# A change to a kernel

A Trainium2 kernel in raw Bass. Each change is traced through the code before it is run; then its result is given, and at the end why.

## The inputs

The reference program's inputs, by name, type and shape:

~~~text
x: float32 [32, 64, 128]
ctx_1024: float32 [32, 64, 128]
mask_Bx1x1xS2_bk0: bool [32, 1, 1, 64]
L0_attn_W_qkv: float32 [128, 384]
L0_attn_b_qkv: float32 [384]
L0_attn_W_proj: float32 [128, 128]
L0_attn_b_proj: float32 [128]
L0_xattn_Wq: float32 [128, 128]
L0_xattn_bq: float32 [128]
L0_xattn_Wk: float32 [128, 128]
L0_xattn_bk: float32 [128]
L0_xattn_Wv: float32 [128, 128]
L0_xattn_bv: float32 [128]
L0_xattn_Wo: float32 [128, 128]
L0_xattn_bo: float32 [128]
L0_ffn_gate_w: float32 [128, 4]
L0_ffn_gate_b: float32 [4]
L0_ffn_sw1: float32 [2, 128, 512]
L0_ffn_sb1: float32 [2, 512]
L0_ffn_sw2: float32 [2, 512, 128]
L0_ffn_sb2: float32 [2, 128]
L0_ffn_rw1: float32 [4, 128, 512]
L0_ffn_rb1: float32 [4, 512]
L0_ffn_rw2: float32 [4, 512, 128]
L0_ffn_rb2: float32 [4, 128]
L1_attn_Wq: float32 [128, 128]
L1_attn_bq: float32 [128]
L1_attn_Wk: float32 [128, 128]
L1_attn_bk: float32 [128]
L1_attn_Wv: float32 [128, 128]
L1_attn_bv: float32 [128]
L1_attn_Wo: float32 [128, 128]
L1_attn_bo: float32 [128]
L1_xattn_Wq: float32 [128, 128]
L1_xattn_Wk: float32 [128, 128]
L1_xattn_Wv: float32 [128, 128]
L1_xattn_Wo: float32 [128, 128]
L1_xattn_rel_bias: float32 [16, 32]
L1_ffn_Wr: float32 [8, 128]
L1_ffn_W1: float32 [8, 128, 512]
L1_ffn_b1: float32 [8, 512]
L1_ffn_W2: float32 [8, 512, 128]
L1_ffn_b2: float32 [8, 128]
~~~

## The kernel

This version passes the check below. Parts that the changes do not touch are left out, as marked.

~~~python
from contextlib import ExitStack
import concourse.bass as bass
import numpy as np
from concourse import mybir
ALU = mybir.AluOpType
ACT = mybir.ActivationFunctionType
AX = mybir.AxisListType
F32 = mybir.dt.float32
F32R = mybir.dt.float32r
BF16 = mybir.dt.bfloat16
B, S, D, H = 32, 64, 128, 16
HD = D // H
P = 128
BT = P // S
T = B * S // P
CH = 4
NCH = T // CH
N = CH * P
F = 512
FB = F // P
NS, NE = 2, 4
NR1 = 8
BUCKETS = 32
EPS = 1e-5
NEG = -1e30
PAIRS = T // 2
H_BUFS = 4
LAG = 3
def _columns(widths):
    at, out = 0, {}
    for name, width in widths:
        out[name] = slice(at, at + width)
        at += width
    return out, at
PACK_A, WIDTH_A = _columns([
    ("wq_lin", D), ("wkv_lin", 2 * D), ("bkv_lin", 2 * D), ("bq_lin", 1),
    ("ident", P), ("head_mask", H), ("block_mask", D), ("B_wo", D), ("B_bo", D), ("B_bv", 1)])
PACK_B, WIDTH_B = _columns([
# ... lines 39 to 47 left out
EXPERT_COLS = 2 * F
W_COLS = (NS + NE + 1) * EXPERT_COLS
W_CHUNK = W_COLS // PAIRS
def w1_block(expert, f):
    at = expert * EXPERT_COLS + f * P
    return slice(at, at + P)
def w2_block(expert, f):
    at = expert * EXPERT_COLS + F + f * P
    return slice(at, at + P)
def after(engine, semaphore, count):
    if not isinstance(count, int) or count > 0:
        engine.wait_ge(semaphore, count)
def sweep(engine, layers, tiles, depth, stages):
    def step(n, k, kk):
        for behind, stage in stages:
            if 0 <= kk - behind < tiles:
                stage(layers[n], k - behind, (kk - behind) % 2)
            elif kk - behind < 0 and n > 0:
                stage(layers[n - 1], tiles + kk - behind, (kk - behind) % 2)
    peeled = depth + 2 - depth % 2
    for n in range(len(layers)):
        for k in range(peeled):
            step(n, k, k)
        with engine.Fori(0, (tiles - peeled) // 2) as i:
            step(n, 2 * i + peeled, peeled)
            step(n, 2 * i + (peeled + 1), peeled + 1)
    for k in range(tiles, tiles + depth):
        step(len(layers) - 1, k, k)
class Layer:
    def __init__(self, name, a, n, own, causal, rope, scale):
        self.name, self.a, self.n, self.own, self.causal, self.rope, self.scale = name, a, n, own, causal, rope, scale
        self.bias = name in "BD"
    def u(self, t):
        return t + self.a * T
    def w(self, t):
        return t + self.n * T
class Ffn:
    def __init__(self, f, n, groups, b1, b2, func, first_block, first_group, h_banks):
        self.f, self.n, self.func, self.b1, self.b2, self.h_banks = f, n, func, b1, b2, h_banks
        self.blocks = [(g, e, i) for g, es in enumerate(groups) for e in es for i in range(FB)]
        self.nb, self.ng = len(self.blocks), len(groups)
        self.last = {max(j for j, b in enumerate(self.blocks) if b[0] == g): g for g in range(self.ng)}
        self.first = {min(j for j, b in enumerate(self.blocks) if b[0] == g): g for g in range(self.ng)}
        self.first_block, self.first_group = first_block, first_group
    def block(self, c, j):
        return c * self.nb + (self.first_block + j + 1)
    def half(self, c, j):
        return c * (self.nb // 2) + ((self.first_block + j) // 2 + 1)
    def group(self, c, g):
        return c * self.ng + (self.first_group + g + 1)
    def group_before(self, c, g):
        if g >= 2:
            return self.group(c, g - 2)
        return self.group(c, max(x for x in range(self.ng) if x % 2 == g % 2) - self.ng)
    def at_gate(self, c, j):
        return isinstance(c, int) and c == 0 and j == min(4, self.nb - 1)
    def w(self, c):
        return CH * c + self.n * T
    def chunks(self, engine, slot):
        furthest = LAG + 5
        peeled = -(-furthest // self.nb)
        def run(c, j, static):
            def at(behind):
                back, jj = 0, j - behind
                while jj < 0:
                    back, jj = back + 1, jj + self.nb
                if static and not 0 <= c - back < NCH:
                    return None
                return c - back, jj
            slot(at)
        for c in range(peeled):
            for j in range(self.nb):
                run(c, j, True)
        with engine.Fori(peeled, NCH) as c:
            for j in range(self.nb):
                run(c, j, False)
        for j in range(furthest + 1):
            run(NCH + j // self.nb, j % self.nb, True)
def build(nc, x, xT_in, ctxT_in, pack_a, pack_b, w_experts, key_mask, out):
    with ExitStack() as ctx:
        def sb(name, shape, dt=F32):
            return ctx.enter_context(nc.sbuf_tensor(name, shape, dt))
        def bank(name, banks=1):
            return ctx.enter_context(nc.psum_tensor(name, [P, 512 * banks], F32))
        def sem(name):
            return ctx.enter_context(nc.semaphore(name))
# ... lines 134 to 178 left out
        var_eps = sb("var_eps", [P, CH, 1])
        rstd = sb("rstd", [P, CH, 1])
        x_hi = sb("x_hi", [P, T * P], F32R)
        x_lo = sb("x_lo", [P, T * P], F32R)
        h = probsT[:].rearrange("p i (j a) b -> p (i j) (a b)", j=2)
        h_hi = sb("h_hi", [P, H_BUFS, N], F32R)
        h_lo = sb("h_lo", [P, H_BUFS, N], F32R)
        yT = probs[:, 0, :, :].rearrange("p (i a) b -> p i (a b)", i=2)
        logitsT = k_heads[0:NR1, 0, :, :, :].rearrange("p b h s -> p (b h s)")
        gates = {n: sb(n, [P, T, NR1]) for n in ("g_shifted", "g_exp", "g_probs", "g_rank", "g_weights")}
        g_max = sb("g_max", [P, T])
        g_sum = sb("g_sum", [P, T])
        g_inv = sb("g_inv", [P, T])
        g_above, g_equal, g_tied, g_before = (
            shifted[:, i * H // 4:(i + 1) * H // 4, :].rearrange("p a (b e j) -> p (a b) e j", e=NE, j=NE)
            for i in range(4))
        ps_scores = bank("ps_scores", 2)
        ps_probsT = bank("ps_probsT", 2)
        ps_qk = bank("ps_qk")
        ps_tr = bank("ps_tr")
        ps_vo = bank("ps_vo")
        ps_y = bank("ps_y")
        scores0, scores1 = ps_scores[:, 0:512], ps_scores[:, 512:1024]
        h_bank = [ps_probsT[:, 0:512], ps_probsT[:, 512:1024], ps_qk[:]]
        y_bank = [ps_tr[:], scores1]
        t_bank = [ps_vo[:], scores0]
        def names(*which):
            return [sem(f"s_{n}") for n in which]
        s_pa, s_pb, s_x_in, s_mask_in, s_out = names("pa", "pb", "x_in", "mask_in", "out")
        s_w_in, s_x_stage, s_kv_stage = ([sem(f"s_{n}{i}") for i in range(2)] for n in ("w_in", "x_stage", "kv_stage"))
        s_bias_mm, s_bo_mm, s_bo, s_bo_D_mm, s_prep, s_half, s_ones, s_rel_bias = names(
            "bias_mm", "bo_mm", "bo", "bo_D_mm", "prep", "half", "ones", "rel_bias")
        s_w_hi, s_w_split, s_lin_proj, s_lin_q, s_lin_kv, s_lin_exp, s_lin_phi = names(
            "w_hi", "w_split", "lin_proj", "lin_q", "lin_kv", "lin_exp", "lin_phi")
        s_lin_state, s_lin_masked, s_lin_out, s_lin_den, s_lin_inv, s_lin_norm, s_lin_res = names(
            "lin_state", "lin_masked", "lin_out", "lin_den", "lin_inv", "lin_norm", "lin_res")
        s_qk_mm, s_qk, s_rope_mul, s_rope, s_k_heads, s_v_mm, s_v_heads = names(
            "qk_mm", "qk", "rope_mul", "rope", "k_heads", "v_mm", "v_heads")
        s_scores, s_max, s_shifted, s_exp, s_sum_inv = names("scores", "max", "shifted", "exp", "sum_inv")
        s_probsT_mm, s_probsT, s_attn_mm, s_attnT, s_proj, s_res = names(
            "probsT_mm", "probsT", "attn_mm", "attnT", "proj", "res")
        s_stats, s_mean, s_var, s_rstd, s_x, s_keep, s_xT_mm, s_xT = names(
            "stats", "mean", "var", "rstd", "x", "keep", "xT_mm", "xT")
        s_x_hi, s_x_lo, s_mm1, s_h, s_h_hi, s_h_lo_even, s_h_lo_odd, s_mm2 = names(
            "x_hi", "x_lo", "mm1", "h", "h_hi", "h_lo_even", "h_lo_odd", "mm2")
        s_yT, s_y_mm, s_mix = names("yT", "y_mm", "mix")
        s_gate_mm, s_gate_row, s_gate_tr, s_gate, s_gate_exp = names(
            "gate_mm", "gate_row", "gate_tr", "gate", "gate_exp")
        def A(name, rows=P):
            return pa[0:rows, PACK_A[name]]
        def W(name, rows=P):
            return pb[0:rows, PACK_B[name]]
        def weight(lay, name):
            name = f"{lay.name}_{name}"
            return A(name) if name in PACK_A else W(name)
        def tile(a, t, tiles=1):
            return a[:, bass.ds(t * P * tiles, P * tiles)]
        def landed(t, p):
            return 8 * (t - p) + 16
        ident = A("ident")
        GATE_STEPS = [11, 5]
        lin = None
        layer_B = Layer("B", 0, 1, False, True, False, HD ** -0.5)
        layer_D = Layer("D", 1, 3, True, True, True, HD ** -0.5)
        layer_E = Layer("E", 2, 4, False, False, False, 1.0)
        ffn_C = Ffn(0, 2, [[0, 1], [2], [3], [4], [5]], "C_b1", "C_b2", ACT.Relu, 0, 0, 3)
        ffn_F = Ffn(1, 5, [[6]], "F_b1", "F_b2", ACT.Gelu, NCH * ffn_C.nb, NCH * ffn_C.ng, 2)
        TURN, STATS, NORM, TURN_X = LAG + 1, LAG + 2, LAG + 3, LAG + 5
        block = ctx.enter_context(nc.Block())
        @block.sync
        def _(sp):
            def load_pair(t, p):
                after(sp, s_lin_proj, t - 1)
                sp.dma_start(x_stage[:, p, :], tile(xT_in, t, 2)).then_inc(s_x_stage[p], 16)
            def load_weights(t, p):
                after(sp, s_w_split, t - 1)
                sp.dma_start(w_raw[:, p, :], w_experts[:, bass.ds(t * W_CHUNK, W_CHUNK)]).then_inc(s_w_in[p], 16)
            sp.dma_start(pa[:], pack_a).then_inc(s_pa, 16)
            load_pair(0, 0)
            load_pair(1, 1)
            sp.dma_start(x_nat[:], x.rearrange("(t p) d -> p t d", p=P)).then_inc(s_x_in, 16)
            load_weights(0, 0)
            load_weights(1, 1)
            sp.dma_start(pb[:], pack_b).then_inc(s_pb, 16)
            sp.dma_start(mask_in, key_mask).then_inc(s_mask_in, 16)
            for t in range(2, PAIRS):
                load_pair(t, t % 2)
                load_weights(t, t % 2)
            for c in range(NCH):
                sp.wait_ge(s_x, ffn_F.w(c) + CH)
                sp.dma_start(out.rearrange("(t p) d -> p t d", p=P)[:, c * CH:(c + 1) * CH, :],
                             x_nat[:, c * CH:(c + 1) * CH, :]).then_inc(s_out, 16)
            sp.wait_ge(s_out, 16 * NCH)
        @block.tensor
        def _(pe):
            def prepare_B():
                pe.matmul(ps_y[:, 0:D], A("B_bv").broadcast_to([P, P]), A("B_wo"), start=True, stop=True)\
                  .then_inc(s_bo_mm, 1)
                pe.wait_ge(s_bo, 1)
            def prepare_DE():
                pe.wait_ge(s_pb, 16)
                pe.wait_ge(s_lin_norm, PAIRS)
                pe.matmul(ps_y[:, 0:D], W("D_bv").broadcast_to([P, P]), W("D_wo"), start=True, stop=True)\
                  .then_inc(s_bo_D_mm, 1)
                pe.wait_ge(s_lin_masked, PAIRS)
                for k in range(S):
                    for b in range(BT):
                        mm = pe.matmul(ps_scores[b * S:(b + 1) * S, k * H:(k + 1) * H],
                                       W("buckets", BUCKETS)[:, S - 1 - k:2 * S - 1 - k], W("rel_bias", BUCKETS),
                                       start=True, stop=True)
                mm.then_inc(s_bias_mm, 1)
            def lin_proj(_, t, p):
                pe.wait_ge(s_x_stage[p], landed(t, p))
                after(pe, s_lin_q, t)
                pe.matmul(ps_qk[:, 0:2 * P], A("wq_lin"), x_stage[:, p, :], start=True, stop=True)
                after(pe, s_lin_kv, t)
                for i in range(2):
                    mm = pe.matmul(ps_vo[:, i * 2 * D:(i + 1) * 2 * D], x_stage[:, p, i * P:(i + 1) * P],
                                   A("wkv_lin"), start=True, stop=True)
                mm.then_inc(s_lin_proj, 1)
            def lin_state(_, t, p):
                pe.wait_ge(s_lin_phi, t + 1)
                after(pe, s_lin_masked, t)
                for i in range(2):
                    for b in range(BT):
                        rows = slice(b * S, (b + 1) * S)
                        mm = pe.matmul(ps_scores[:, b * 512 + i * (D + 1):b * 512 + (i + 1) * (D + 1)],
                                       phi[rows, p, (2 + i) * P:(3 + i) * P], v_ones[rows, p, i, :],
                                       start=True, stop=True)
                mm.then_inc(s_lin_state, 1)
            def lin_out(_, t, p):
                pe.wait_ge(s_lin_masked, t + 1)
                after(pe, s_lin_norm, t)
                for i in range(2):
                    for b in range(BT):
                        mm = pe.matmul(ps_y[b * S:(b + 1) * S, i * (D + H):(i + 1) * (D + H)],
                                       phi[:, p, i * P + b * S:i * P + (b + 1) * S], kv_masked[:, p, i, b, :],
                                       start=True, stop=True)
                mm.then_inc(s_lin_out, 1)
            def lin_turn(_, t, p):
                pe.wait_ge(s_x, 2 * t + 2)
                after(pe, s_xT, 2 * t)
                for i in range(2):
                    mm = pe.transpose(ps_tr[:, i * P:(i + 1) * P], x_new[:, 2 * p + i, :], ident)
                mm.then_inc(s_xT_mm, 2)
            def project_qk(lay, t, p):
                u = lay.u(t)
                if lay is layer_B:
                    pe.wait_ge(s_lin_q, PAIRS)
                if lay is layer_D:
                    pe.wait_ge(s_h, NCH * ffn_C.nb)
                after(pe, s_qk, u)
                pe.wait_ge(s_kv_stage[p], 2 * landed(u, p))
                pe.wait_ge(s_xT, lay.w(t) - (T - 1))
                tokens = kv_stage[:, p, :, 0, :]
                def project(name, i, source):
                    return pe.matmul(ps_qk[:, i * P:(i + 1) * P], weight(lay, name), source, start=True, stop=True)
                mm = project("wq", 0, tile(xT, t))
                mm = project("wk", 1, tokens)
                if lay.rope:
                    project("wq_turned", 2, tile(xT, t))
                    mm = project("wk_turned", 3, tokens)
                mm.then_inc(s_qk_mm, 1)
            def project_v(lay, t, p):
                u = lay.u(t)
                if lay is layer_B:
                    pe.wait_ge(s_lin_kv, PAIRS)
                if lay is layer_D:
                    pe.wait_ge(s_mix, NCH * ffn_C.ng)
                after(pe, s_attnT, u - 1)
                for b in range(BT):
                    mm = pe.matmul(ps_vo[:, b * D:(b + 1) * D], kv_stage[:, p, b, :, :], weight(lay, "wv"),
                                   start=True, stop=True)
                mm.then_inc(s_v_mm, 1)
            def project_out(lay, t, p):
                u = lay.u(t)
                pe.wait_ge(s_attnT, u + 1)
                if lay is layer_B:
                    pe.wait_ge(s_prep, 1)
                after(pe, s_res, u)
                pe.matmul(ps_y[:, 0:D], attnT[:, p, :], weight(lay, "wo"), start=True, stop=True)\
                  .then_inc(s_proj, 1)
            def scores(lay, t, p):
                u = lay.u(t)
                if lay is layer_B:
                    pe.wait_ge(s_rel_bias, 1)
                if lay is layer_D:
                    pe.wait_ge(s_yT, NCH * ffn_C.ng)
                pe.wait_ge(s_k_heads, u + 1)
                after(pe, s_shifted, u)
                for half in range(2):
                    cols = slice(half * 512, (half + 1) * 512)
                    whole = ps_scores[:, cols].rearrange("p (h k) -> p h k", k=S)
                    some = slice(half * H // 2, (half + 1) * H // 2)
                    if lay.causal:
                        pe.matmul(whole, id16[:], causal[:].unsqueeze(1).broadcast_to([P, H // 2, S]),
                                  start=True, stop=False, skip_group_check=True)
                    else:
                        pe.matmul(whole, select[:], key_neg[:, t, :].unsqueeze(1).broadcast_to([BT, H // 2, S]),
                                  start=True, stop=False, skip_group_check=True)
                        pe.matmul(ps_scores[:, cols], ident, rel_bias[:, some, :],
                                  start=False, stop=False, skip_group_check=True)
                    for b in range(BT):
                        mm = pe.matmul(ps_scores[b * S:(b + 1) * S, cols], qk[:, p, b * S:(b + 1) * S],
                                       k_heads[:, p, b, some, :], start=False, stop=True, skip_group_check=True)
                mm.then_inc(s_scores, 1)
            def turn_probs(lay, t, p):
                u = lay.u(t)
                pe.wait_ge(s_exp, u + 1)
                for half in range(2):
                    after(pe, s_probsT, 2 * u - 1 + half)
                    for pair in range(half * H // 4, (half + 1) * H // 4):
                        mm = pe.transpose(ps_probsT[:, pair * P:(pair + 1) * P],
                                          probs[:, p, 2 * pair:2 * pair + 2, :], ident)
                    mm.then_inc(s_probsT_mm, 1)
            def attend(lay, t, p):
                u = lay.u(t)
                if isinstance(t, int) and t == T - 1 and lay is not layer_D:
                    pe.wait_ge(s_v_heads, u + 1)
                else:
                    pe.wait_ge(s_v_heads, u + 2)
                pe.wait_ge(s_probsT, 2 * u + 2)
                for b in range(BT):
                    for odd in range(2):
                        for strip in range(4):
                            rows = slice(32 * strip, 32 * strip + 32)
                            pe.matmul(ps_vo[rows, 2 * D + b * S:2 * D + (b + 1) * S], v_heads[:, p, b, odd, rows],
                                      probsT[:, p, 2 * strip + odd, b * S:(b + 1) * S],
                                      start=(odd == 0), stop=(odd == 1), skip_group_check=True)
                for odd in range(2):
                    for strip in range(4):
                        rows = slice(32 * strip, 32 * strip + 32)
                        mm = pe.matmul(ps_vo[rows, 3 * D:4 * D], W("value_mask")[:, odd * D:odd * D + 32],
                                       probsT[:, p, 2 * strip + odd, :],
                                       start=(odd == 0), stop=(odd == 1), skip_group_check=True)
                mm.then_inc(s_attn_mm, 1)
            def turn_x(lay, t, p):
                w = lay.w(t)
                pe.wait_ge(s_x, w + 1)
                pe.wait_ge(s_xT, w)
                if lay is layer_D:
                    pe.wait_ge(s_yT, NCH * ffn_C.ng)
                pe.transpose(ps_tr[:, 0:P], x_new[:, p, :], ident).then_inc(s_xT_mm, 1)
            def gate(ffn, name, experts):
                for c in range(NCH):
                    pe.wait_ge(s_xT, ffn.w(c) - T + CH)
                    if c == 0 and ffn.f:
                        pe.wait_ge(s_res, 3 * T)
                        pe.wait_ge(s_attnT, 3 * T)
                    elif c == 0:
                        pe.wait_ge(s_res, T)
                        pe.wait_ge(s_attnT, T)
                    after(pe, s_gate_row, ffn.f * NCH + c - 1)
                    pe.matmul((ps_y, ps_vo)[c % 2][0:experts, :], W(name), xT[:, c * N:(c + 1) * N],
                              start=True, stop=True).then_inc(s_gate_mm, 1)
                pe.wait_ge(s_gate_row, (ffn.f + 1) * NCH)
                for t in range(T):
                    mm = pe.transpose(ps_y[:, t * experts:(t + 1) * experts], logitsT[0:experts, t * P:(t + 1) * P],
                                      ident[0:experts, 0:experts])
                mm.then_inc(s_gate_tr, 1)
            def feed_forward(ffn, gate_name, experts):
                pe.wait_ge(s_w_split, PAIRS)
                pe.wait_ge(s_probsT, 2 * (T if ffn.f == 0 else 3 * T))
                pe.wait_ge(s_qk, T if ffn.f == 0 else 3 * T)
                def slot(at):
                    if (now := at(0)) is not None:
                        c, j = now
                        g, e, i = ffn.blocks[j]
                        pe.wait_ge(s_x_lo, c + (ffn.f * NCH + 1))
                        after(pe, s_h, ffn.block(c, j) - ffn.h_banks)
                        for n, (w, v) in enumerate(((w_hi, x_hi), (w_hi, x_lo), (w_lo, x_hi))):
                            mm = pe.matmul(h_bank[j % ffn.h_banks], w[:, w1_block(e, i)], v[:, bass.ds(c * N, N)],
                                           start=(n == 0), stop=(n == 2))
                        mm.then_inc(s_mm1, 1)
                        if ffn.at_gate(c, j):
                            gate(ffn, gate_name, experts)
                    if (then := at(LAG)) is not None:
                        c, j = then
                        g, e, i = ffn.blocks[j]
                        pe.wait_ge(s_h_lo_odd if j % 2 else s_h_lo_even, ffn.half(c, j))
                        pe.wait_ge(s_h_hi, ffn.block(c, j))
                        if j in ffn.first:
                            after(pe, s_yT, ffn.group_before(c, g))
                            if ffn.first_group + g < 2 and isinstance(c, int) and c == 0:
                                pe.wait_ge(s_xT, ffn.n * T)
                                pe.wait_ge(s_shifted, T)
                            if ffn.f and isinstance(c, int) and c == 0:
                                pe.wait_ge(s_xT, ffn.n * T)
                        for n, (w, v) in enumerate(((w_hi, h_hi), (w_hi, h_lo), (w_lo, h_hi))):
                            mm = pe.matmul(y_bank[g % 2], w[:, w2_block(e, i)], v[:, j % H_BUFS, :],
                                           start=(j in ffn.first and n == 0), stop=(j in ffn.last and n == 2))
                        mm.then_inc(s_mm2, 1)
                    if (then := at(TURN)) is not None and then[1] in ffn.last:
                        c, g = then[0], ffn.last[then[1]]
                        pe.wait_ge(s_yT, ffn.group(c, g))
                        after(pe, s_mix, ffn.group_before(c, g))
                        if isinstance(c, int) and c == 0:
                            pe.wait_ge(s_gate_row, (ffn.f + 1) * NCH)
                            pe.wait_ge(s_shifted, T if ffn.f == 0 else 3 * T)
                        for t in range(CH):
                            mm = pe.transpose(t_bank[g % 2][:, t * P:(t + 1) * P],
                                              yT[:, g % 2, t * P:(t + 1) * P], ident)
                        mm.then_inc(s_y_mm, 1)
                    if ffn.f == 0 and (then := at(TURN_X)) is not None and then[1] == ffn.nb - 1:
                        c = then[0]
                        pe.wait_ge(s_x, ffn.w(c) + CH)
                        pe.wait_ge(s_xT, ffn.w(c))
                        pe.wait_ge(s_gate, GATE_STEPS[0])
                        for t in range(CH):
                            mm = pe.transpose(ps_y[:, t * P:(t + 1) * P], x_new[:, t, :], ident)
                        mm.then_inc(s_xT_mm, CH)
                ffn.chunks(pe, slot)
            pe.wait_ge(s_pa, 16)
            prepare_B()
            sweep(pe, [lin], PAIRS, 3, [(0, lin_proj), (1, lin_state), (3, lin_turn), (2, lin_out)])
            prepare_DE()
            attention = [(1, project_qk), (2, project_v), (4, project_out), (2, scores), (3, turn_probs),
                         (3, attend), (4, turn_x)]
            sweep(pe, [layer_B], T, 4, attention)
            feed_forward(ffn_C, "C_gate", NE)
            sweep(pe, [layer_D, layer_E], T, 4, attention)
            feed_forward(ffn_F, "F_gate", NR1)
        @block.scalar
        def _(act):
            def lin_q(_, t, p):
                act.wait_ge(s_lin_proj, t + 1)
                act.activation(z[:, p, 0:2 * P], ps_qk[:, 0:2 * P], ACT.Identity, bias=A("bq_lin"))\
                   .then_inc(s_lin_q, 1)
            def lin_exp(_, t, p):
                act.wait_ge(s_lin_q, t + 1)
                act.wait_ge(s_lin_kv, t + 1)
                after(act, s_lin_phi, t - 1)
                act.activation(r_z[:, p, :], z[:, p, :], ACT.Relu)
                act.activation(e_z[:, p, :], z[:, p, :], ACT.Exp).then_inc(s_lin_exp, 1)
            def round_weights(_, t, p):
                act.wait_ge(s_w_in[p], landed(t, p))
                act.copy(w_hi[:, bass.ds(t * W_CHUNK, W_CHUNK)], w_raw[:, p, :]).then_inc(s_w_hi, 1)
            def lin_turn(_, t, p):
                act.wait_ge(s_xT_mm, 2 * t + 2)
                act.copy(tile(xT, t, 2), ps_tr[:, 0:2 * P]).then_inc(s_xT, 2)
            def load_tokens(lay, t, p):
                if lay.own:
                    act.wait_ge(s_xT, lay.w(t) - (T - 1))
                after(act, s_v_mm, lay.u(t) - 1)
                source = xT if lay.own else ctxT_in
                for copy in range(2):
                    act.dma_start(kv_stage[:, p, :, copy, :], tile(source, t).rearrange("p (b s) -> p b s", b=BT))\
                      .then_inc(s_kv_stage[p], 16)
            def take_qk(lay, t, p):
                u = lay.u(t)
                if lay is layer_B:
                    act.wait_ge(s_pb, 16)
                act.wait_ge(s_qk_mm, u + 1)
                if lay.rope:
                    after(act, s_rope_mul, t - 1)
                    for i, b in enumerate(("bq", "bk", "bq_turned", "bk_turned")):
                        last = act.activation(qk_raw[:, p, i * P:(i + 1) * P], ps_qk[:, i * P:(i + 1) * P],
                                              ACT.Identity, bias=weight(lay, b))
                else:
                    after(act, s_scores, u - 1)
                    after(act, s_k_heads, u - 1)
                    if lay.bias:
                        act.activation(qk[:, p, 0:P], ps_qk[:, 0:P], ACT.Identity, bias=weight(lay, "bq"))
                        last = act.activation(qk[:, p, P:2 * P], ps_qk[:, P:2 * P], ACT.Identity,
                                              bias=weight(lay, "bk"))
                    else:
                        last = act.copy(qk[:, p, :], ps_qk[:, 0:2 * P])
                last.then_inc(s_qk, 1)
            def take_probsT(lay, t, p):
                u = lay.u(t)
                after(act, s_attn_mm, u - 1)
                for half in range(2):
                    act.wait_ge(s_probsT_mm, 2 * u + 1 + half)
                    act.copy(probsT[:, p, half * H // 4:(half + 1) * H // 4, :],
                             ps_probsT[:, half * 512:(half + 1) * 512]).then_inc(s_probsT, 1)
            def exponentiate(lay, t, p):
                u = lay.u(t)
                act.wait_ge(s_shifted, u + 1)
                after(act, s_probsT_mm, 2 * u - 2)
                act.activation(probs[:, p, :, :], shifted[:], ACT.Exp, scale=lay.scale).then_inc(s_exp, 1)
            def take_xT(lay, t, p):
                act.wait_ge(s_xT_mm, lay.w(t) + 1)
                act.copy(tile(xT, t), ps_tr[:, 0:P]).then_inc(s_xT, 1)
            def gate(ffn, experts):
                for c in range(NCH):
                    act.wait_ge(s_gate_mm, ffn.f * NCH + c + 1)
                    dst, src = logitsT[0:experts, c * N:(c + 1) * N], (ps_y, ps_vo)[c % 2][0:experts, :]
                    if ffn.f == 0:
                        last = act.activation(dst, src, ACT.Identity, bias=W("C_gate_bias", experts))
                    else:
                        last = act.copy(dst, src)
                    last.then_inc(s_gate_row, 1)
                for c in range(1, NCH):
                    round_x(ffn, c)
                act.wait_ge(s_gate, GATE_STEPS[0] * ffn.f + 2)
                act.activation(gates["g_exp"][:, :, 0:experts], gates["g_shifted"][:, :, 0:experts], ACT.Exp)\
                   .then_inc(s_gate_exp, 1)
            def round_x(ffn, c):
                act.wait_ge(s_xT, ffn.w(c) - T + CH)
                act.copy(x_hi[:, c * N:(c + 1) * N], xT[:, c * N:(c + 1) * N]).then_inc(s_x_hi, 1)
            def feed_forward(ffn, experts):
                round_x(ffn, 0)
                act.wait_ge(s_attn_mm, T if ffn.f == 0 else 3 * T)
                def slot(at):
                    if (now := at(0)) is not None:
                        c, j = now
                        act.wait_ge(s_mm1, ffn.block(c, j))
                        after(act, s_h_hi, ffn.block(c, j) - H_BUFS)
                        after(act, s_h_lo_odd if j % 2 else s_h_lo_even, ffn.half(c, j) - H_BUFS // 2)
                        act.activation(h[:, j % H_BUFS, :], h_bank[j % ffn.h_banks], ffn.func,
                                       bias=W(ffn.b1)[:, j:j + 1]).then_inc(s_h, 1)
                        if ffn.at_gate(c, j):
                            gate(ffn, experts)
                    if (then := at(LAG)) is not None and then[1] in ffn.last:
                        c, g = then[0], ffn.last[then[1]]
                        act.wait_ge(s_mm2, ffn.block(*then))
                        after(act, s_y_mm, ffn.group_before(c, g))
                        if ffn.f == 0 and g == 0:
                            last = act.activation(yT[:, 0, :], y_bank[0], ACT.Identity, bias=b2_shared[:],
                                                  scale=1.0 / NS)
                        else:
                            col = g + 1 if ffn.f == 0 else 0
                            last = act.activation(yT[:, g % 2, :], y_bank[g % 2], ACT.Identity,
                                                  bias=W(ffn.b2)[:, col:col + 1])
                        last.then_inc(s_yT, 1)
                    if ffn.f == 0 and (then := at(TURN_X)) is not None and then[1] == ffn.nb - 1:
                        c = then[0]
                        act.wait_ge(s_xT_mm, ffn.w(c) + CH)
                        act.copy(xT[:, bass.ds(c * N, N)], ps_y[:]).then_inc(s_xT, CH)
                ffn.chunks(act, slot)
            act.wait_ge(s_pa, 16)
            sweep(act, [lin], PAIRS, 3, [(0, lin_q), (3, lin_turn), (0, lin_exp), (0, round_weights)])
            attention = [(1, take_qk), (3, take_probsT), (2, exponentiate), (4, take_xT), (0, load_tokens)]
            sweep(act, [layer_B], T, 4, attention)
            feed_forward(ffn_C, NE)
            sweep(act, [layer_D, layer_E], T, 4, attention)
            feed_forward(ffn_F, NR1)
        @block.vector
        def _(dve):
            def norm_statistics(i):
                dve.bn_stats(stats[:, i, :], y[:, i, :]).then_inc(s_stats, 1)
            def norm_variance(first, w, tiles=1):
                for i in range(first, first + tiles):
                    last = dve.bn_aggr(mean_var[:, i, :], stats[:, i, :])
                last.then_inc(s_mean, tiles)
                dve.wait_ge(s_mean, w + tiles)
                some = slice(first, first + tiles)
                dve.tensor_scalar(var_eps[:, some, :], mean_var[:, some, 1:2], EPS, None, ALU.add)\
                   .then_inc(s_var, tiles)
            def norm_apply(i, w, buffers, dst=None):
                dve.wait_ge(s_rstd, w + 1)
                if dst is None:
                    after(dve, s_xT_mm, w - (buffers - 1))
                    after(dve, s_keep, w - (buffers - 1))
                    dst = x_new[:, i, :]
                dve.tensor_scalar(dst, y[:, i, :], mean_var[:, i, 0:1], rstd[:, i, :], ALU.subtract, ALU.mult)\
                   .then_inc(s_x, 1)
            def prepare_B():
                dve.memset(v_ones[:, :, :, D:D + 1], 1.0).then_inc(s_ones, 1)
                dve.wait_ge(s_bo_mm, 1)
                dve.tensor_tensor(bo_B[:], ps_y[:, 0:D], A("B_bo"), ALU.add).then_inc(s_bo, 1)
            def prepare_DE():
                dve.wait_ge(s_pb, 16)
                dve.tensor_copy(id16[:], ident)
                dve.tensor_copy(causal[:], W("causal"))
                dve.tensor_copy(select[:], W("select", BT))
                dve.tensor_tensor(b2_shared[:], W("C_b2")[:, 0:1], W("C_b2")[:, 1:2], ALU.add).then_inc(s_ones, 1)
                dve.wait_ge(s_mask_in, 16)
                dve.tensor_scalar(key_neg[:], mask_in, -NEG, NEG, ALU.mult, ALU.add)
                dve.wait_ge(s_ones, 2)
                dve.tensor_scalar(b2_shared[:], b2_shared[:], 1.0 / NS, None, ALU.mult)
                dve.wait_ge(s_bo_D_mm, 1)
                dve.tensor_tensor(bo_D[:], ps_y[:, 0:D], W("D_bo"), ALU.add).then_inc(s_prep, 1)
                dve.wait_ge(s_bias_mm, 1)
                dve.tensor_copy(rel_bias[:].rearrange("p h k -> p k h"),
                                ps_scores[:].rearrange("p (k h) -> p k h", h=H)).then_inc(s_rel_bias, 1)
            def lin_kv(_, t, p):
                dve.wait_ge(s_lin_proj, t + 1)
                after(dve, s_lin_exp, t - 1)
                after(dve, s_lin_state, t - 1)
                both = ps_vo[:].rearrange("p (i c) -> p i c", i=2)
                bias = A("bkv_lin").rearrange("p (i d) -> p i d", i=2)
                dve.tensor_tensor(z[:, p, 2 * P:4 * P].rearrange("p (i d) -> p i d", i=2), both[:, :, 0:D],
                                  bias[:, 0:1, :].broadcast_to([P, 2, D]), ALU.add)
                dve.tensor_tensor(v_ones[:, p, :, 0:D], both[:, :, D:2 * D],
                                  bias[:, 1:2, :].broadcast_to([P, 2, D]), ALU.add).then_inc(s_lin_kv, 1)
            def lin_masked(_, t, p):
                dve.wait_ge(s_lin_state, t + 1)
                after(dve, s_lin_out, t - 1)
                for b in range(BT):
                    state = ps_scores[:, b * 512:b * 512 + 2 * (D + 1)].rearrange("p (i c) -> p i c", i=2)
                    dve.tensor_tensor(kv_masked[:, p, :, b, 0:D], state[:, :, 0:D],
                                      A("block_mask").unsqueeze(1).broadcast_to([P, 2, D]), ALU.mult)
                    last = dve.tensor_tensor(kv_masked[:, p, :, b, D:D + H],
                                             state[:, :, D:D + 1].broadcast_to([P, 2, H]),
                                             A("head_mask").unsqueeze(1).broadcast_to([P, 2, H]), ALU.mult)
                last.then_inc(s_lin_masked, 1)
            def lin_out(_, t, p):
                dve.wait_ge(s_lin_out, t + 1)
                both = ps_y[:, 0:2 * (D + H)].rearrange("p (i c) -> p i c", i=2)
                dve.tensor_scalar(den[:], both[:, :, D:D + H], 1e-6, None, ALU.add).then_inc(s_lin_den, 1)
                dve.wait_ge(s_lin_den, t + 1)
                dve.reciprocal(den_inv[:], den[:]).then_inc(s_lin_inv, 1)
                dve.wait_ge(s_lin_inv, t + 1)
                dve.tensor_tensor(o_lin[:].rearrange("p i (h m) -> p i h m", h=H),
                                  both[:, :, 0:D].rearrange("p i (h m) -> p i h m", h=H),
                                  den_inv[:].unsqueeze(3).broadcast_to([P, 2, H, HD]), ALU.mult)\
                   .then_inc(s_lin_norm, 1)
                dve.wait_ge(s_lin_norm, t + 1)
                dve.tensor_tensor(y[:, 2 * p:2 * p + 2, :], o_lin[:], x_nat[:, bass.ds(2 * t, 2), :], ALU.add)\
                   .then_inc(s_lin_res, 1)
                dve.wait_ge(s_lin_res, t + 1)
                norm_statistics(2 * p)
                norm_statistics(2 * p + 1)
                dve.wait_ge(s_stats, 2 * t + 2)
            def lin_phi(_, t, p):
                dve.wait_ge(s_lin_exp, t + 1)
                after(dve, s_lin_out, t - 1)
                dve.scalar_tensor_tensor(phi[:, p, :], e_z[:, p, :], 1.0, r_z[:, p, :], ALU.min, ALU.add)\
                   .then_inc(s_lin_phi, 1)
            def lin_norm_variance(_, t, p):
                norm_variance(2 * p, 2 * t, 2)
            def lin_norm_apply(_, t, p):
                for i in range(2):
                    norm_apply(2 * p + i, 2 * t + i, CH)
            def rotate(lay, t, p):
                if not lay.rope:
                    return
                dve.wait_ge(s_qk, lay.u(t) + 1)
                after(dve, s_rope, t)
                by = lambda name: W(name).unsqueeze(1).broadcast_to([P, 2 * BT, S])
                parts = qk_raw[:, p, :].rearrange("p (i s) -> p i s", s=S)
                dve.tensor_tensor(straight[:].rearrange("p (i s) -> p i s", s=S), parts[:, 0:2 * BT, :],
                                  by("cos"), ALU.mult)
                dve.tensor_tensor(turned[:].rearrange("p (i s) -> p i s", s=S), parts[:, 2 * BT:4 * BT, :],
                                  by("sin"), ALU.mult).then_inc(s_rope_mul, 1)
                dve.wait_ge(s_rope_mul, t + 1)
                after(dve, s_scores, lay.u(t) - 1)
                after(dve, s_k_heads, lay.u(t) - 1)
                dve.tensor_tensor(qk[:, p, :], straight[:], turned[:], ALU.add).then_inc(s_rope, 1)
            def normalize_heads(lay, t, p):
                u = lay.u(t)
                dve.wait_ge(s_attn_mm, u + 1)
                dve.reciprocal(sum_inv[:], ps_vo[:, 3 * D:4 * D]).then_inc(s_sum_inv, 1)
                dve.wait_ge(s_sum_inv, u + 1)
                after(dve, s_proj, u - 1)
                dve.tensor_tensor(attnT[:, p, :], ps_vo[:, 2 * D:3 * D], sum_inv[:], ALU.mult)\
                   .then_inc(s_attnT, 1)
            def take_v(lay, t, p):
                u = lay.u(t)
                dve.wait_ge(s_v_mm, u + 1)
                after(dve, s_attn_mm, u - 1)
                dve.tensor_tensor(
                    v_heads[:, p, :, :, :],
                    ps_vo[:, 0:2 * D].rearrange("p (b d) -> p b d", b=BT).unsqueeze(2).broadcast_to([P, BT, 2, D]),
                    W("value_mask").rearrange("p (o d) -> p o d", o=2).unsqueeze(1).broadcast_to([P, BT, 2, D]),
                    ALU.mult).then_inc(s_v_heads, 1)
            def add_residual(lay, t, p):
                u = lay.u(t)
                dve.wait_ge(s_proj, u + 1)
                dve.wait_ge(s_keep, lay.w(t) - (T - 1))
                dve.tensor_tensor(y[:, p, :], ps_y[:, 0:D], x_nat[:, t, :], ALU.add).then_inc(s_res, 1)
                dve.wait_ge(s_res, u + 1)
                norm_statistics(p)
            def find_max(lay, t, p):
                u = lay.u(t)
                dve.wait_ge(s_scores, u + 1)
                dve.tensor_reduce(row_max[:], ps_scores[:].rearrange("p (h k) -> p h k", h=H), AX.X, ALU.max)\
                   .then_inc(s_max, 1)
            def shift(lay, t, p):
                u = lay.u(t)
                dve.wait_ge(s_max, u + 1)
                after(dve, s_exp, u)
                dve.tensor_tensor(shifted[:], ps_scores[:].rearrange("p (h k) -> p h k", h=H),
                                  row_max[:].unsqueeze(2).broadcast_to([P, H, S]), ALU.subtract)\
                   .then_inc(s_shifted, 1)
            def wait_statistics(lay, t, p):
                dve.wait_ge(s_stats, lay.w(t) + 1)
            def attention_variance(lay, t, p):
                norm_variance(p, lay.w(t))
            def attention_norm(lay, t, p):
                norm_apply(p, lay.w(t), 2)
            def gate(ffn, experts):
                count = [GATE_STEPS[0] * ffn.f]
                def link(instruction):
                    count[0] += 1
                    instruction.then_inc(s_gate, 1)
                    dve.wait_ge(s_gate, count[0])
                g = {n: t[:, :, 0:experts] for n, t in gates.items()}
                over = lambda t: t[:].unsqueeze(2).broadcast_to([P, T, experts])
                for c in range(1, NCH):
                    split_x(ffn, c)
                dve.wait_ge(s_gate_tr, ffn.f + 1)
                logits = ps_y[:, 0:T * experts].rearrange("p (t e) -> p t e", e=experts)
                link(dve.tensor_reduce(g_max[:], logits, AX.X, ALU.max))
                link(dve.tensor_tensor(g["g_shifted"], logits, over(g_max), ALU.subtract))
                dve.wait_ge(s_gate_exp, ffn.f + 1)
                link(dve.tensor_reduce(g_sum[:], g["g_exp"], AX.X, ALU.add))
                link(dve.reciprocal(g_inv[:], g_sum[:]))
                link(dve.tensor_tensor(g["g_probs"], g["g_exp"], over(g_inv), ALU.mult))
                if ffn.f == 0:
                    probs_e = g["g_probs"].unsqueeze(3).broadcast_to([P, T, NE, NE])
                    probs_j = g["g_probs"].unsqueeze(2).broadcast_to([P, T, NE, NE])
# ... lines 782 to 790 left out
            def split_x(ffn, c):
                dve.wait_ge(s_x_hi, ffn.f * NCH + c + 1)
                cols = slice(c * N, (c + 1) * N)
                dve.tensor_tensor(x_lo[:, cols], xT[:, cols], x_hi[:, cols].bitcast(F32), ALU.subtract)\
                   .then_inc(s_x_lo, 1)
# ... lines 796 to 813 left out
            def feed_forward(ffn, experts):
                split_x(ffn, 0)
                def slot(at):
                    if (now := at(0)) is not None:
                        c, j = now
                        dve.wait_ge(s_h, ffn.block(c, j))
                        after(dve, s_mm2, ffn.block(c, j) - H_BUFS)
                        dve.tensor_copy(h_hi[:, j % H_BUFS, :], h[:, j % H_BUFS, :]).then_inc(s_h_hi, 1)
                        if j % 2 == 0:
                            dve.wait_ge(s_h_hi, ffn.block(c, j))
                            dve.tensor_tensor(h_lo[:, j % H_BUFS, :], h[:, j % H_BUFS, :],
                                              h_hi[:, j % H_BUFS, :].bitcast(F32), ALU.subtract)\
                               .then_inc(s_h_lo_even, 1)
                        if ffn.at_gate(c, j):
                            gate(ffn, experts)
                    if (then := at(TURN)) is not None and then[1] in ffn.last:
                        mix(ffn, then[0], ffn.last[then[1]])
                    if (then := at(STATS)) is not None and then[1] == ffn.nb - 1:
                        c = then[0]
                        dve.wait_ge(s_mix, ffn.group(c, ffn.ng - 1))
                        for t in range(CH):
                            norm_statistics(t)
                        dve.wait_ge(s_stats, ffn.w(c) + CH)
                    if (then := at(NORM)) is not None and then[1] == ffn.nb - 1:
                        norm_variance(0, ffn.w(then[0]), CH)
                    if (then := at(NORM + 1)) is not None and then[1] == ffn.nb - 1:
                        c = then[0]
                        for t in range(CH):
                            norm_apply(t, ffn.w(c) + t, CH, x_nat[:, c * CH + t, :] if ffn.f else None)
                ffn.chunks(dve, slot)
# ... lines 844 to 848 left out
            prepare_DE()
            attention = [(4, normalize_heads), (1, rotate), (2, take_v), (4, add_residual), (4, wait_statistics),
                         (2, find_max), (4, attention_variance), (2, shift), (4, attention_norm)]
            sweep(dve, [layer_B], T, 4, attention)
            feed_forward(ffn_C, NE)
            sweep(dve, [layer_D, layer_E], T, 4, attention)
            feed_forward(ffn_F, NR1)
        @block.gpsimd
        def _(pool):
            def inverse_deviation(first, w, tiles=1):
                some = slice(first, first + tiles)
                pool.wait_ge(s_var, w + tiles)
                pool.tensor_tensor(rstd[:, some, 0], var_eps[:, some, 0],
                                   minus_half[:, 0:1].broadcast_to([P, tiles]), ALU.pow).then_inc(s_rstd, tiles)
            def keep(i, w, dst, bias):
                pool.wait_ge(s_x, w + 1)
                if bias is None:
                    last = pool.tensor_copy(dst, x_new[:, i, :])
                else:
                    last = pool.tensor_tensor(dst, x_new[:, i, :], bias[:], ALU.add)
                last.then_inc(s_keep, 1)
            def split_weights(_, t, p):
                cols = bass.ds(t * W_CHUNK, W_CHUNK)
                pool.wait_ge(s_w_hi, t + 1)
                pool.tensor_tensor(w_lo[:, cols], w_raw[:, p, :], w_hi[:, cols].bitcast(F32), ALU.subtract)\
                    .then_inc(s_w_split, 1)
            def lin_deviation(_, t, p):
                inverse_deviation(2 * p, 2 * t, 2)
            def lin_keep(_, t, p):
                for i in range(2):
                    keep(2 * p + i, 2 * t + i, x_nat[:, 2 * t + i, :], bo_B)
            def k_to_heads(lay, t, p, b):
                return pool.tensor_tensor(
                    k_heads[:, p, b, :, :],
                    qk[:, p, P + b * S:P + (b + 1) * S].unsqueeze(1).broadcast_to([P, H, S]),
                    A("head_mask").unsqueeze(2).broadcast_to([P, H, S]), ALU.mult)
            def first_batch(lay, t, p):
                pool.wait_ge(s_rope if lay.rope else s_qk, t + 1 if lay.rope else lay.u(t) + 1)
                after(pool, s_scores, lay.u(t) - 1)
                k_to_heads(lay, t, p, 0)
            def second_batch(lay, t, p):
                k_to_heads(lay, t, p, 1).then_inc(s_k_heads, 1)
            def deviation(lay, t, p):
                inverse_deviation(p, lay.w(t))
            def keep_x(lay, t, p):
                keep(p, lay.w(t), x_nat[:, t, :], None)
            def feed_forward(ffn):
                def slot(at):
                    if (now := at(0)) is not None and now[1] % 2:
                        c, j = now
                        pool.wait_ge(s_h_hi, ffn.block(c, j))
                        after(pool, s_mm2, ffn.block(c, j) - H_BUFS)
                        pool.tensor_tensor(h_lo[:, j % H_BUFS, :], h[:, j % H_BUFS, :],
                                           h_hi[:, j % H_BUFS, :].bitcast(F32), ALU.subtract)\
                            .then_inc(s_h_lo_odd, 1)
                    if (then := at(NORM)) is not None and then[1] == ffn.nb - 1:
                        inverse_deviation(0, ffn.w(then[0]), CH)
                    if ffn.f == 0 and (then := at(NORM + 2)) is not None and then[1] == ffn.nb - 1:
                        c = then[0]
                        for t in range(CH):
                            keep(t, ffn.w(c) + t, x_nat[:, c * CH + t, :], bo_D)
                ffn.chunks(pool, slot)
# ... lines 911 to 914 left out
            pool.wait_ge(s_rel_bias, 1)
            attention = [(1, first_batch), (4, deviation), (1, second_batch), (4, keep_x)]
            sweep(pool, [layer_B], T, 4, attention)
            feed_forward(ffn_C)
            sweep(pool, [layer_D, layer_E], T, 4, attention)
            feed_forward(ffn_F)
def constants():
# ... lines 922 to 931 left out
    angle = (np.arange(1, S + 1, dtype=f32)[None, :] * np.tile(theta, 2)[feature % HD][:, None]).astype(f32)
# ... lines 933 to 949 left out
    def column(a):
        return np.asarray(a, np.float32).reshape(-1, P).T
    def rows(a):
        return np.broadcast_to(a.reshape(1, -1), (P, a.size))
# ... lines 954 to 979 left out
    def pack(columns, width):
        out = np.zeros((P, width), np.float32)
        for name, where in columns.items():
            out[0:part[name].shape[0], where] = part[name]
        return out
# ... lines 985 to 992 left out
def kernel(**inputs):
# ... lines 994 to 997 left out
    for name, a in arrays(inputs).items():
        a = np.ascontiguousarray(a)
        given[f"in_{name}"] = a
        args.append(nc.dram_tensor(f"in_{name}", a.shape, mybir.dt.from_np(a.dtype), kind="ExternalInput").ap())
    result = nc.dram_tensor("result", (B * S, D), F32, kind="ExternalOutput").ap()
# ... lines 1003 to 1006 left out
~~~

## The check

Each version is built for the chip and then run in the instruction-level simulator with its race detector on. The run must end, and the outputs must be finite and agree with the reference within bounds. A version can fail by a data race, a semaphore race, a deadlock, NaN or inf, wrong values, a read of memory that it has not written, or a refusal by the build. The simulator fills memory that was never written with NaN and refuses most reads of bytes that still belong to an earlier tile.

## Change 1, to the kernel above

~~~diff
--- before.py
+++ after.py
@@ -608,7 +608,7 @@
                 ffn.chunks(act, slot)
             act.wait_ge(s_pa, 16)
             sweep(act, [lin], PAIRS, 3, [(0, lin_q), (3, lin_turn), (0, lin_exp), (0, round_weights)])
-            attention = [(1, take_qk), (3, take_probsT), (2, exponentiate), (4, take_xT), (0, load_tokens)]
+            attention = [(1, take_qk), (0, load_tokens), (3, take_probsT), (2, exponentiate), (4, take_xT)]
             sweep(act, [layer_B], T, 4, attention)
             feed_forward(ffn_C, NE)
             sweep(act, [layer_D, layer_E], T, 4, attention)
~~~

### Trace

1. The diff has one hunk, the scalar engine's `attention` list. `(0, load_tokens)` moves from last to second, behind `(1, take_qk)` and ahead of `take_probsT`, `exponentiate` and `take_xT`. The stage touches `kv_stage[:, p]`, reads `xT` or `ctxT_in`, waits on `s_xT` and `s_v_mm`, and increments `s_kv_stage[p]` by 32 through two DMAs. Both scalar attention sweeps use the list; offsets, counts and shapes stay.

2. Work at step k is now `take_qk(k-1)`, `load_tokens(k)`, `take_probsT(k-3)`, `exponentiate(k-2)`, `take_xT(k-4)`. The stage has `after(act, s_v_mm, lay.u(t) - 1)`, so load(k) blocks until `project_v(k-2)` completes. Three copies now stand behind that wait. Question: does `project_v(k-2)` need one of them?

3. `project_v(k-2)` is in tensor step k, behind `project_qk(k-1)`. The latter waits `s_qk >= k-1`, which is `take_qk(k-2)` of scalar step k-1, and `kv_stage` of tile k-1, issued in scalar step k-1. Neither is behind the new wait.

4. `project_v(k-2)` itself waits `s_attnT >= k-3`, met by `normalize_heads(k-4)`, first in vector step k. That needs `attend(k-4)` of tensor step k-1, which waits `s_probsT >= 2(k-4)+2`, produced by `take_probsT(k-4)` in scalar step k-1. It also waits `s_v_heads >= k-2`, from `take_v(k-3)` in vector step k-1, fed by `project_v(k-3)`. The chain stays before scalar step k.

5. Everything left in step k-1 must also finish. `turn_probs(k-4)` needs `exponentiate(k-4)`, scalar step k-2. `scores(k-3)` needs `take_qk(k-3)` through `s_k_heads`, scalar step k-2. `turn_x(k-5)` needs `s_xT` from `take_xT(k-6)`, scalar step k-2. On the vector engine, `shift(k-3)` needs `exponentiate(k-4)`, and `rotate(k-2)` needs `take_qk(k-2)`, still ahead of load(k-1) in its step. The pool's `deviation(k-5)` and `keep_x(k-5)` depend on vector results of that step. No edge returns to a displaced copy of step k.

6. First trips, layer B: loads 0 and 1 ask for counts -1 and 0, so no `s_v_mm` wait. Load 2 asks for 1: `project_v(B,0)` in tensor step 2, after `project_qk(B,1)`, which wants `s_qk >= 1` from `take_qk(B,0)` in scalar step 1. It is already issued. A middle trip, k = 8, asks for 7: `project_v(6)`, requiring `s_attnT >= 5`, `attend(4)` and `take_probsT(4)` of scalar step 7. The loop peels six steps and keeps parity, so the slots match.

7. Boundary D to E, T = 16. Load(E,0) has u = 32 and waits `s_v_mm >= 31`: `project_v(D,14)`, tensor step (E,0). It needs `s_attnT >= 29`, hence `normalize_heads(D,12)` and `take_probsT(D,12)`, done at scalar (D,15). Load(E,1) waits 32, `project_v(D,15)` in step (E,1), needing `take_probsT(D,13)`, done at (E,0). The special wait `s_v_heads >= u + 2` for D's last tile needs `take_v(E,0)`, fed by the load at (E,0). Layer D's load 2 waits 17; `project_v(D,0)` needs `s_mix` from the finished feed-forward, whose scalar part precedes this sweep. In drain steps k = 16..19 the load is skipped, as before.

8. Data: did the DMA rely on the copies formerly ahead of it? For D it reads `xT` tile t under `s_xT >= 2T+t+1`. These counts come before the sweep. `take_xT(k-4)` writes another tile, and tile t is rewritten four steps later through `project_qk(t)`, which waited for both DMAs. B and E read DRAM.

9. `kv_stage[p]` reuse: load(t) follows `project_v(t-2)`, behind `project_qk(t-2)`; the Trainium skill's TensorE page has matmuls complete in program order, so both readers are finished. The same path puts the wait `2 * landed(u, p)` for t-2 (32 at first, then 64) before the next increments on that semaphore. The DMA page's full-count rule and warning about two DMAs sharing one semaphore are met: the pair's whole 32 is awaited.

10. Weighing: the copies gain an earlier wait and lose none; the DMA keeps its own guards. The riskiest access is the earlier overwrite of `kv_stage[:, p]`, closed by `after(act, s_v_mm, lay.u(t) - 1)`. The possible cycle through `take_probsT` closes because `attend(k-4)` uses the preceding step's copy. The forecast is a pass.

Verdict before the run: it passes the check (chance of passing: 95 in 100).

### Result

The version failed with a data race.

~~~text
PsumBankConflict: PSUM bank conflict (core 0): PE WRITE(ps_vo) and the earlier DVE READ(ps_vo) both use PSUM bank 6, partitions 0-31, and nothing orders them: the earlier instruction is DVE instruction #155 and engine PE is only synchronized with DVE instructions through #154.
Prior Instruction I-4597 : DVE TensorTensor wait:S[s_v_mm]>=1 out=[dt.float32@v_heads_set:[[1024, 128], [1, 512]]] in=[dt.float32@ps_vo_set:[[512, 128], [128, 2], [0, 2], [1, 128]], dt.float32@pb_set+1847:[[2583, 128], [0, 2], [1, 256]]] op=AluOpType.mult  update:S[s_v_heads]++1
Current Instruction I-417 :  PE Matmult wait:S[s_lin_kv]>=8 out=[dt.float32@ps_vo_set:[[512, 128], [1, 128]]] in=[dt.float32@pb_set+256:[[2583, 128], [1, 128]], dt.float32@kv_stage_set+256:[[512, 128], [1, 128]]] start_tensor_calc=True stop_tensor_calc=True tile_size=(128, 128) tile_position=(0, 0) 
~~~

## Trying a fix

The message pairs `project_v(B,1)`'s first matmul, PE I-417, with `take_v(B,0)`, DVE #155 (I-4597, waiting `s_v_mm` >= 1). Both use PSUM bank 6; PE knows DVE only through #154. For u = 1, `after(pe, s_attnT, u - 1)` emits no wait. Formerly `load_tokens(2)` followed `exponentiate(0)`, whose `s_shifted >= 1` came after `take_v(0)`; `project_qk(2)`, ahead of `project_v(1)`, inherited that order through `s_kv_stage[0]`. Moving `load_tokens` forward cut this path. Layer D's tile 1 has the same gap: u = 17 waits `s_attnT >= 16`, satisfied by layer B. Later tiles are covered because `normalize_heads(t-2)` follows `take_v(t-1)`. The repair must make `project_v(t)` wait for `take_v(t-1)`: `s_v_heads >= u`, placed at the write, covers both layers and keeps the early load.

~~~diff
--- before.py
+++ after.py
@@ -347,4 +347,5 @@
                     pe.wait_ge(s_mix, NCH * ffn_C.ng)
                 after(pe, s_attnT, u - 1)
+                after(pe, s_v_heads, u)
                 for b in range(BT):
                     mm = pe.matmul(ps_vo[:, b * D:(b + 1) * D], kv_stage[:, p, b, :, :], weight(lay, "wv"),
~~~

`s_v_heads >= u` proves that `take_v(t-1)` has finished reading `ps_vo`, at tile 1 of layers B and D as elsewhere. A cycle is the new risk, but `take_v(t-1)` stands in vector step t+1 and needs `project_v(t-1)` from tensor step t+1, while the wait is in tensor step t+2. Another order once inherited from `exponentiate` may be missing; the other PSUM writers have printed guards, so a pass is likely. Chance of passing: 90 in 100.

The patched version passed the check.

The run confirms that `s_v_heads >= u` suffices; layer D's gap was not tested alone, and the patched version was not run on a chip. The patch cures the fault and keeps the early load. Beyond tile 1 of layers B and D the wait repeats order already present, so no overlap is given up. The same order could be supplied in `load_tokens`, by `after(act, s_v_heads, lay.u(t) - 1)`; that form was not run.

## Why change 1 failed

The rule is on the Trainium skill's PSUM page: two engines in one bank and quadrant at once collide, and the hardware does not stall. Before the change, only the scalar queue's wait on `shift(t-1)`, passed on by the load's semaphore, kept the tile 1 pair apart. Results on a chip could be wrong, also by plain overwriting of unread values; this was not run on one.

The trace in hindsight. Step 10 was wrong to forecast a pass from "the copies gain an earlier wait and lose none; the DMA keeps its own guards", and to name the overwrite of `kv_stage[:, p]` as the riskiest access. The DMA loses what it inherited from `exponentiate(k-2)`, above all the wait on `s_shifted`. Step 8 asked only whether the DMA's own source relied on the copies formerly ahead of it, and step 9 only whether `kv_stage` reuse was safe. No step asked what the tensor engine learnt from `s_kv_stage[p]`, or visited the reuse of `ps_vo` by `project_v` against `take_v`.

Step 6 passed close by. It worked out the first loads and saw counts that give no wait, but did not evaluate the guard of `project_v` at u = 1. No remaining tensor wait up to `project_v(1)` covers `take_v(0)`: `s_qk >= 2`, for example, comes from `take_qk(1)`, whose waits on `s_scores` and `s_k_heads` have count 0. Step 7 likewise left tile 1 of layer D unvisited. The deadlock arithmetic of steps 3 to 7 holds on recount.

To carry over. When an instruction that raises a semaphore, such as a DMA issue, is moved ahead of other work on its queue, list every wait that work performed and find which consumers of that semaphore relied on it. Check first the early trips of each layer, where a guard such as `after(pe, s_attnT, u - 1)` has count 0 or a count that an earlier layer has already met.
